# Ordering the first exponential after the last projection chunk, and a credit scheme for the result slots on the sync queue

A Trainium2 kernel in raw Bass, reviewed for correctness before it was run.

## The reference

~~~python
import numpy as np
import jax
import jax.numpy as jnp
def _softmax(x, axis=-1):
    return jax.nn.softmax(x, axis=axis)
def _gelu(x):
    return jax.nn.gelu(x, approximate=True)
def _silu(x):
    return jax.nn.silu(x)
def _sigmoid(x):
    return jax.nn.sigmoid(x)
def _layernorm(x, axis=-1, eps=1e-5):
    m = jnp.mean(x, axis=axis, keepdims=True)
    v = jnp.var(x, axis=axis, keepdims=True)
    return (x - m) / jnp.sqrt(v + eps)
def _scatter_add(tgt, idx, src, axis=0):
    return tgt.at[idx].add(src)
def _segment_sum(src, seg, n):
    return jax.ops.segment_sum(src, seg, n)
kernel_name = 'mk_conv_seq_d1_conv_nchw256_136b67'
def setup_inputs(seed: int = 0):
    np.random.seed(seed)
    _w = jnp.asarray
    def _rec_inputs():
        import jax
        import jax.numpy as jnp
        _gk = jax.random.key(seed)
        x = -0.0002928 + 1 * jax.random.normal(jax.random.fold_in(_gk, 1), (4, 256, 64, 64), jnp.float32)
        return x
    x = _rec_inputs()
    def _L0_conv_setup():
        import jax, jax.numpy as jnp
        import numpy as np
        B, C, H, W = (4, 256, 64, 64)
        CK = C // 8
        key = jax.random.key(seed)
        ks = jax.random.split(key, 9)
        s = 0.02
        return {'x': jax.random.normal(ks[0], (B, C, H, W), dtype=jnp.float32), 'Wq': jax.random.normal(ks[1], (CK, C), dtype=jnp.float32) * s, 'bq': jnp.zeros((CK,), dtype=jnp.float32), 'Wk': jax.random.normal(ks[2], (CK, C), dtype=jnp.float32) * s, 'bk': jnp.zeros((CK,), dtype=jnp.float32), 'Wv': jax.random.normal(ks[3], (C, C), dtype=jnp.float32) * s, 'bv': jnp.zeros((C,), dtype=jnp.float32), 'gamma': jnp.asarray(0.01, dtype=jnp.float32), 'Wf': jax.random.normal(ks[4], (C, 2 * C), dtype=jnp.float32) * s, 'bf': jnp.zeros((C,), dtype=jnp.float32)}
    _L0_conv_all = _L0_conv_setup()
    _L0_conv_in = {k: v for k, v in _L0_conv_all.items() if k in ('Wq', 'bq', 'Wk', 'bk', 'Wv', 'bv', 'gamma', 'Wf', 'bf', )}
    del _L0_conv_all
    return {
        "x": x,
        "L0_conv_Wq": _L0_conv_in["Wq"],
        "L0_conv_bq": _L0_conv_in["bq"],
        "L0_conv_Wk": _L0_conv_in["Wk"],
        "L0_conv_bk": _L0_conv_in["bk"],
        "L0_conv_Wv": _L0_conv_in["Wv"],
        "L0_conv_bv": _L0_conv_in["bv"],
        "L0_conv_gamma": _L0_conv_in["gamma"],
        "L0_conv_Wf": _L0_conv_in["Wf"],
        "L0_conv_bf": _L0_conv_in["bf"],
    }
def reference(x, L0_conv_Wq, L0_conv_bq, L0_conv_Wk, L0_conv_bk, L0_conv_Wv, L0_conv_bv, L0_conv_gamma, L0_conv_Wf, L0_conv_bf):
    import jax
    import jax.numpy as jnp
    def _L0_conv_ref(x, Wq, bq, Wk, bk, Wv, bv, gamma, Wf, bf):
        import jax, jax.numpy as jnp
        import numpy as np
        B, C, H, W = (4, 256, 64, 64)
        CK = C // 8
        b, c, h, w = x.shape
        n = h * w
        xf = x.reshape(b, c, n)
        q = jnp.einsum('oc,bcn->bon', Wq, xf) + bq[None, :, None]
        k = jnp.einsum('oc,bcn->bon', Wk, xf) + bk[None, :, None]
        v = jnp.einsum('oc,bcn->bon', Wv, xf) + bv[None, :, None]
        d_k = q.shape[1]
        att = jnp.einsum('bdi,bdj->bij', q, k) / jnp.sqrt(jnp.asarray(d_k, x.dtype))
        att = jax.nn.softmax(att, axis=-1)
        out = jnp.einsum('bcj,bij->bci', v, att).reshape(b, c, h, w)
        out = gamma * out
        cat = jnp.concatenate([out, x], axis=1)
        fused = jnp.einsum('oc,bchw->bohw', Wf, cat) + bf[None, :, None, None]
        return fused
    def _gn(v, G=32, eps=1e-5):
        B_, C_, H_, W_ = v.shape
        g = v.reshape(B_, G, C_ // G, H_, W_)
        m = jnp.mean(g, axis=(2, 3, 4), keepdims=True)
        s = jnp.var(g, axis=(2, 3, 4), keepdims=True)
        return ((g - m) / jnp.sqrt(s + eps)).reshape(v.shape)
    def _ln_c(v, eps=1e-6):
        m = jnp.mean(v, axis=1, keepdims=True)
        s = jnp.var(v, axis=1, keepdims=True)
        return (v - m) / jnp.sqrt(s + eps)
    def _ln_t(v, eps=1e-5):
        m = jnp.mean(v, axis=-1, keepdims=True)
        s = jnp.var(v, axis=-1, keepdims=True)
        return (v - m) / jnp.sqrt(s + eps)
    def _to_tokens(v):
        B_, C_, H_, W_ = v.shape
        return v.reshape(B_, C_, H_ * W_).transpose(0, 2, 1)
    def _from_tokens(t, like):
        B_, C_, H_, W_ = like.shape
        return t.transpose(0, 2, 1).reshape(B_, C_, H_, W_)
    x = _L0_conv_ref(x, L0_conv_Wq, L0_conv_bq, L0_conv_Wk, L0_conv_bk, L0_conv_Wv, L0_conv_bv, L0_conv_gamma, L0_conv_Wf, L0_conv_bf)
    return x
_drawn_inputs = setup_inputs
def setup_inputs(seed=0):
    import zlib
    import numpy as np
    out = dict(_drawn_inputs(seed))
    spreads = {'L0_conv_bq': (0.0, 2.0),
     'L0_conv_bk': (0.0, 2.0),
     'L0_conv_bv': (0.0, 2.0),
     'L0_conv_bf': (0.0, 0.1)}
    factors = {'L0_conv_Wq': 25.934, 'L0_conv_Wk': 25.584, 'L0_conv_Wv': 25.517}
    for name, (base, spread) in spreads.items():
        noise = np.random.default_rng([zlib.crc32(name.encode()), seed]).standard_normal(out[name].shape)
        drawn = base * np.exp(spread * noise) if base else spread * noise
        out[name] = jnp.asarray(drawn.astype(out[name].dtype))
    for name, factor in factors.items():
        out[name] = (out[name] * factor).astype(out[name].dtype)
    return out
~~~

## The kernel before

This version failed with a data race:

~~~text
RaceCondition: Single-core race (core 0)
WRITE(ps_p) without proper synchronization with prior op READ(ps_p) which is Activation instruction #94, but this WRITE is only synchronized with Activation instructions through #93.
Prior Instruction I-6147 : ACT Activation wait:S[conv_stored1]>=112 out=[dt.float32@conv_st_set+512:[[1024, 128], [1, 512]]] in=[dt.float32@ps_p_set+512:[[1024, 128], [1, 512]], dt.float32@bias_set+1:[[2, 128], [1, 1]], 1, 0] func=ActivationFunctionType.Identity  update:S[conv_done]++1
Current Instruction I-6150 : ACT Activation out=[dt.float32@ps_p_set:[[1024, 128], [1, 1024]]] in=[dt.float32@raw_set:[[12288, 128], [1, 1024]], 0, 0.1767766952966369, 0] func=ActivationFunctionType.Exp  update:S[p_done]++1
~~~

~~~python
import concourse.bass as bass
from concourse import mybir
from contextlib import ExitStack
F32 = mybir.dt.float32
F32R = mybir.dt.float32r
ALU = mybir.AluOpType
ACT = mybir.ActivationFunctionType
AX_X = mybir.AxisListType.X
P = 128
W = 512
def attention_conv(nc, x, wkqT, wv, wf1T, wf2T, vectors, out):
    IMAGES, C_IN, N = x.shape
    CK = wkqT.shape[1] // 2
    VECTORS = vectors.shape[1]
    KT = C_IN // P
    CHUNKS = N // W
    JT = N // P
    JC = W // P
    I = 256
    BLOCKS = N // I
    IT = I // P
    JQ = 4
    QUADS = JT // JQ
    STEPS = BLOCKS * QUADS
    SLOTS = 12
    AHEAD = 12
    HALVES = 2 * STEPS
    BANKS = 3
    CV = C_IN + 2
    OUTS = 3
    R3 = 3 * CK
    SCALE = float(CK) ** -0.5
    assert C_IN == KT * P == 2 * P and R3 == 96 and CHUNKS == 8 and BLOCKS == 16 and QUADS == 8 and OUTS == 3
    BETWEEN = {4: 8, 5: 9, 6: 10, 7: 11}
    MADE = {q: k for k, q in enumerate((0, 1, 2, 3, 8, 4, 9, 5, 10, 6, 7, 11))}
    USES = [len(range(r, BLOCKS, OUTS)) for r in range(OUTS)]
    x_v = x.rearrange("b (k p) n -> b p k n", p=P)
    out_v = out.rearrange("b (k p) n -> b p k n", p=P)
    conv_d = nc.dram_tensor("conv_d", (IMAGES, C_IN, N), F32, kind="Internal").ap()
    conv_v = conv_d.rearrange("b (k p) n -> b p k n", p=P)
    with ExitStack() as ctx:
        def sb(name, shape, dt):
            return ctx.enter_context(nc.sbuf_tensor(name, shape, dt))
        def sem(name):
            return ctx.enter_context(nc.semaphore(name))
        keys = sb("keys", [R3, N], F32R)
        queries = sb("queries", [R3, N], F32R)
        val_hi = sb("val_hi", [P, JT, CV], F32R)
        val_lo = sb("val_lo", [P, JT, C_IN], F32R)
        raw = sb("raw", [P, SLOTS, JQ, I], F32)
        hi = sb("hi", [P, 2, JQ * I], F32R)
        lo = sb("lo", [P, 2, JQ * I], F32R)
        xf = sb("xf", [P, 2, KT, W], F32)
        conv_st = sb("conv_st", [P, KT, W], F32)
        result = sb("result", [P, OUTS, KT, I], F32)
        o_norm = sb("o_norm", [P, IT, C_IN], F32)
        top = sb("top", [P, 2, JQ, I], F32)
        top_m = sb("top_m", [P, OUTS, I], F32)
        top_j = sb("top_j", [P, I], F32)
        top_col = sb("top_col", [P, IT], F32)
        top_wide = sb("top_wide", [P, IT, P], F32)
        inv = sb("inv", [P, IT], F32)
        ident = sb("ident", [P, P], F32)
        wvf_hi = sb("wvf_hi", [P, KT, C_IN], F32R)
        wvf_lo = sb("wvf_lo", [P, KT, C_IN], F32R)
        wf2_hi = sb("wf2_hi", [P, KT, C_IN], F32R)
        wf2_lo = sb("wf2_lo", [P, KT, C_IN], F32R)
        wkq_hi = sb("wkq_hi", [P, KT, 4, CK], F32R)
        wkq_lo = sb("wkq_lo", [P, KT, 4, CK], F32R)
        kq = sb("kq", [P, W], F32R)
        place_k = sb("place_k", [P, R3], F32R)
        place_q = sb("place_q", [P, R3], F32R)
        vec = sb("vec", [P, VECTORS], F32)
        bias = sb("bias", [P, KT], F32)
        bv_c, bf_c, gam = vec[:, 0:KT], vec[:, KT:2 * KT], vec[:, 2 * KT:2 * KT + 1]
        bkq = vec[:, 2 * KT + 1:2 * KT + 2]
        wv_raw = raw[:, 8, 0:2]
        wf1_raw = raw[:, 8, 2:4]
        wf2_raw = raw[:, 9, 0:2]
        wkq_raw = raw[:, 9, 2, 0:KT * 2 * CK].rearrange("p (k n) -> p k n", k=KT)
        ps_s = ctx.enter_context(nc.psum_tensor("ps_s", [P, BANKS, 2, I], F32))
        ps_p = ctx.enter_context(nc.psum_tensor("ps_p", [P, 2, W], F32))
        ps_t = ctx.enter_context(nc.psum_tensor("ps_t", [P, W], F32))
        ps_o = ctx.enter_context(nc.psum_tensor("ps_o", [P, 2, W], F32))
        wkq_loaded, wvf_loaded, wf2_loaded = sem("wkq_loaded"), sem("wvf_loaded"), sem("wf2_loaded")
        vec_loaded = sem("vec_loaded")
        wkq_hi_done, wf2_hi_done, wvf_hi_done = sem("wkq_hi_done"), sem("wf2_hi_done"), sem("wvf_hi_done")
        wkq_split, wf2_split, wvf_split = sem("wkq_split"), sem("wf2_split"), sem("wvf_split")
        wvf_ready, id_zeroed, id_made, ones_done = sem("wvf_ready"), sem("id_zeroed"), sem("id_made"), sem("ones_done")
        x_loaded = [sem(f"x_loaded{i}") for i in range(2)]
        x_hi_done, x_split = sem("x_hi_done"), sem("x_split")
        kq_ready, kq_hi_done, kq_split = sem("kq_ready"), sem("kq_hi_done"), sem("kq_split")
        k_placed, q_placed, k_out, q_out = sem("k_placed"), sem("q_placed"), sem("k_out"), sem("q_out")
        conv_ready, conv_done = sem("conv_ready"), sem("conv_done")
        conv_stored = [sem(f"conv_stored{i}") for i in range(2)]
        v_ready, v_hi_done, v_free = sem("v_ready"), sem("v_hi_done"), sem("v_free")
        s_ready, raw_done, max_done = sem("s_ready"), sem("raw_done"), sem("max_done")
        top_j_done, top_t_ready, top_col_done = sem("top_j_done"), sem("top_t_ready"), sem("top_col_done")
        top_wide_done, m_ready = sem("top_wide_done"), sem("m_ready")
        m_done, sub0_done = sem("m_done"), sem("sub0_done")
        sub_done, hi_done, p_done, lo_done, pv_done = (
            sem("sub_done"), sem("hi_done"), sem("p_done"), sem("lo_done"), sem("pv_done"))
        o_half_ready = sem("o_half_ready")
        inv_done, o_scaled, o_turned, finished = sem("inv_done"), sem("o_scaled"), sem("o_turned"), sem("finished")
        conv_loaded = [sem(f"conv_loaded{i}") for i in range(OUTS)]
        stored = [sem(f"stored{i}") for i in range(OUTS)]
        def span(c):
            return slice(c * W, (c + 1) * W)
        def snap(eng, value):
            return value if isinstance(value, int) else eng.snap(value)
        def images(eng, project, attend, finish_last):
            def project_image(b, first):
                for c in range(CHUNKS):
                    project(b, c, first)
            def attend_image(b, last_image):
                attend(b, 0, 0, last_image)
                with eng.Fori(0, 4) as t:
                    for k in range(1, 4):
                        attend(b, t * 3 + k, k % 3, last_image)
                for n in range(13, BLOCKS):
                    attend(b, n, n % 3, last_image)
            project_image(0, True)
            with eng.Fori(0, IMAGES - 1) as b:
                attend_image(b, False)
                project_image(b + 1, False)
            attend_image(IMAGES - 1, True)
            finish_last(IMAGES)
        block = ctx.enter_context(nc.Block())
        @block.sync
        def _(sp):
            def load_x(b, c):
                sp.dma_start(xf[:, c % 2], x_v[bass.ds(b, 1), :, :, span(c)].rearrange(
                    "b p k n -> p (b k) n")).then_inc(x_loaded[c % 2], 16)
            def store_conv(b, c):
                for ot in range(KT):
                    sp.wait_ge(conv_done, b * (2 * CHUNKS) + (2 * c + ot + 1))
                    sp.dma_start(conv_v[bass.ds(b, 1), :, ot, span(c)].rearrange("b p n -> p (b n)"),
                                 conv_st[:, ot]).then_inc(conv_stored[ot], 16)
            def load_conv(b, n):
                sp.dma_start(result[:, n % OUTS], conv_v[bass.ds(b, 1), :, :, n * I:(n + 1) * I].rearrange(
                    "b p k n -> p (b k) n")).then_inc(conv_loaded[n % OUTS], 16)
            def store(b, n):
                sp.wait_ge(finished, b * BLOCKS + (n + 1))
                sp.dma_start(out_v[bass.ds(b, 1), :, :, n * I:(n + 1) * I].rearrange("b p k n -> p (b k) n"),
                             result[:, n % OUTS]).then_inc(stored[n % OUTS], 16)
            def project_image(b):
                for c in range(CHUNKS):
                    if c + 2 < CHUNKS:
                        sp.wait_ge(x_split, b * CHUNKS + (c + 1))
                        load_x(b, c + 2)
                    store_conv(b, c)
            def attend_image(b, last_image):
                if not last_image:
                    for c in range(2):
                        sp.wait_ge(x_split, b * CHUNKS + (CHUNKS - 1 + c))
                        load_x(b + 1, c)
                for i in range(2):
                    sp.wait_ge(conv_stored[i], b * (16 * CHUNKS) + 16 * CHUNKS)
                for n in range(OUTS):
                    load_conv(b, n)
                all_stored = [snap(sp, b * (16 * uses) + 16 * uses) for uses in USES]
                for n in range(BLOCKS):
                    store(b, n)
                    if n + OUTS < BLOCKS:
                        sp.wait_ge(stored[n % OUTS], b * (16 * USES[n % OUTS]) + 16 * (n // OUTS + 1))
                        load_conv(b, n + OUTS)
                for i in range(OUTS):
                    sp.wait_ge(stored[i], all_stored[i])
            load_x(0, 0)
            sp.dma_start(vec[:], vectors).then_inc(vec_loaded, 16)
            sp.dma_start(wf2_raw, wf2T.rearrange("(k p) n -> p k n", p=P)).then_inc(wf2_loaded, 16)
            sp.dma_start(wv_raw, wv.rearrange("(k p) n -> p k n", p=P)).then_inc(wvf_loaded, 16)
            sp.dma_start(wf1_raw, wf1T.rearrange("(k p) n -> p k n", p=P)).then_inc(wvf_loaded, 16)
            load_x(0, 1)
            project_image(0)
            with sp.Fori(0, IMAGES - 1) as b:
                attend_image(b, False)
                project_image(b + 1)
            attend_image(IMAGES - 1, True)
        @block.tensor
        def _(pe):
            def fold_weights():
                pe.wait_ge(wvf_loaded, 32)
                pe.wait_ge(vec_loaded, 16)
                for ct in range(KT):
                    for k in range(KT):
                        nc.tensor.matmul(ps_o[:, ct, 0:C_IN], wv_raw[:, k, ct * P:(ct + 1) * P], wf1_raw[:, k, :],
                                         start=(k == 0), stop=(k == KT - 1))
                for ot in range(KT):
                    for k in range(KT):
                        last = nc.tensor.matmul(ps_s[:, 0, ot, 0:1], wf1_raw[:, k, ot * P:(ot + 1) * P], bv_c[:, k:k + 1],
                                                start=(k == 0), stop=(k == KT - 1))
                last.then_inc(wvf_ready, 1)
            def product3(dst, a_hi, a_lo, b_hi, b_lo, halfway=None):
                terms = [(a, b, k) for k in range(KT) for a, b in ((a_hi, b_hi), (a_hi, b_lo), (a_lo, b_hi))]
                for i, (a, b, k) in enumerate(terms):
                    if i == len(terms) // 2 and halfway:
                        halfway()
                    last = nc.tensor.matmul(dst, a(k), b(k), start=(i == 0), stop=(i == len(terms) - 1))
                return last
            def x_hi(c):
                return hi[:, c % 2].rearrange("p (k n) -> p k n", k=KT)
            def x_lo(c):
                return lo[:, c % 2].rearrange("p (k n) -> p k n", k=KT)
            def scores(base, made, bank, jq, n):
                for half in range(2):
                    h = 2 * made + half
                    if not isinstance(h, int) or h >= BANKS:
                        pe.wait_ge(max_done, base + (h - 2))
                    for jl in range(2):
                        j = jq * JQ + 2 * half + jl
                        last = nc.tensor.matmul(ps_s[:, (bank + half) % BANKS, jl], keys[:, j * P:(j + 1) * P],
                                                queries[:, bass.ds(n * I, I)], start=True, stop=True)
                    last.then_inc(s_ready, 1)
            def turn_top(B, done):
                if done is not None:
                    pe.wait_ge(finished, done)
                pe.wait_ge(top_j_done, B + 1)
                for i in range(IT):
                    last = nc.tensor.transpose(ps_t[:, i * P:(i + 1) * P], top_j[:, i * P:(i + 1) * P], ident[:])
                last.then_inc(top_t_ready, 1)
            def spread_top(B):
                pe.wait_ge(top_wide_done, B + 1)
                for i in range(IT):
                    last = nc.tensor.transpose(ps_t[:, I + i * P:I + (i + 1) * P], top_wide[:, i], ident[:])
                last.then_inc(m_ready, 1)
            def turn_out(B):
                pe.wait_ge(o_scaled, B * IT)
                for i in range(IT):
                    for k in range(KT):
                        last = nc.tensor.transpose(ps_t[:, k * I + i * P:k * I + (i + 1) * P],
                                                   o_norm[:, i, k * P:(k + 1) * P], ident[:])
                last.then_inc(o_turned, 1)
            def project(b, c, first):
                C = snap(pe, b * CHUNKS + c)
                start = first and c == 0
                finishing = not first and c == 0
                last_chunk = c == CHUNKS - 1
                def project_kq(c, C):
                    pe.wait_ge(x_split, C + 1)
                    product3(ps_p[:, 0], lambda k: wkq_hi[:, k], lambda k: wkq_lo[:, k],
                             lambda k: x_hi(c)[:, k, :], lambda k: x_lo(c)[:, k, :]).then_inc(kq_ready, 1)
                def place_kq():
                    pe.wait_ge(kq_split, C + 1)
                    nc.tensor.matmul(ps_p[0:R3, 0], place_k[:], kq[:], start=True, stop=True).then_inc(k_placed, 1)
                    if not start:
                        pe.wait_ge(conv_done, C * 2)
                    nc.tensor.matmul(ps_p[0:R3, 1], place_q[:], kq[:], start=True, stop=True).then_inc(q_placed, 1)
                def convolve(dst, ot, halfway=None):
                    product3(dst, lambda k: wf2_hi[:, k, ot * P:(ot + 1) * P],
                             lambda k: wf2_lo[:, k, ot * P:(ot + 1) * P],
                             lambda k: x_hi(c)[:, k, :], lambda k: x_lo(c)[:, k, :], halfway).then_inc(conv_ready, 1)
                def project_values(j):
                    if j % 2 == 0:
                        pe.wait_ge(v_free, C * 2 + (j // 2 + 1))
                    last = product3(ps_o[:, j // 2, (j % 2) * C_IN:(j % 2 + 1) * C_IN],
                                    lambda k: x_hi(c)[:, k, j * P:(j + 1) * P], lambda k: x_lo(c)[:, k, j * P:(j + 1) * P],
                                    lambda k: wvf_hi[:, k], lambda k: wvf_lo[:, k])
                    if j % 2:
                        last.then_inc(v_ready, 1)
                def early_scores(q):
                    scores(b * HALVES, MADE[q], 2 * MADE[q] % BANKS, q % QUADS, q // QUADS)
                if last_chunk:
                    place_kq()
                    project_values(0)
                    pe.wait_ge(k_out, C + 1)
                    early_scores(c)
                    project_values(1)
                    convolve(ps_p[:, 0], 0)
                    project_values(2)
                    project_values(3)
                    turn_top(b * BLOCKS, None)
                    early_scores(BETWEEN[c])
                    pe.wait_ge(q_out, C + 1)
                    convolve(ps_p[:, 1], 1, lambda: spread_top(b * BLOCKS))
                    return
                if start:
                    pe.wait_ge(wkq_split, 1)
                elif finishing:
                    pe.wait_ge(lo_done, b * STEPS)
                else:
                    pe.wait_ge(k_out, C)
                project_kq(c, C)
                if start:
                    fold_weights()
                    pe.wait_ge(wvf_split, 1)
                    pe.wait_ge(ones_done, 1)
                if finishing:
                    turn_out(b * BLOCKS)
                project_values(0)
                project_values(1)
                if start:
                    pe.wait_ge(wf2_split, 1)
                elif finishing:
                    pe.wait_ge(finished, b * BLOCKS)
                else:
                    pe.wait_ge(conv_done, C * 2)
                convolve(ps_t[:], 0, place_kq)
                project_values(2)
                project_values(3)
                pe.wait_ge(k_out, C + 1)
                if c == CHUNKS - 2:
                    project_kq(c + 1, C + 1)
                if c in BETWEEN:
                    early_scores(BETWEEN[c])
                pe.wait_ge(q_out, C + 1)
                convolve(ps_p[:, 1], 1)
                early_scores(c)
            def attend(b, n, r, last_image):
                B = snap(pe, b * BLOCKS + n)
                Q = snap(pe, B * QUADS)
                H = snap(pe, Q * 2)
                first, last_block = isinstance(n, int) and n == 0, isinstance(n, int) and n == BLOCKS - 1
                def scores_ahead(t):
                    if isinstance(n, int) and n * QUADS + t + AHEAD >= STEPS:
                        return
                    a = t + AHEAD
                    for half in range(2):
                        pe.wait_ge(max_done, H + (2 * a + half - 2))
                        for jl in range(2):
                            j = a % QUADS * JQ + 2 * half + jl
                            last = nc.tensor.matmul(ps_s[:, (2 * (QUADS * r + a) + half) % BANKS, jl],
                                                    keys[:, j * P:(j + 1) * P],
                                                    queries[:, bass.ds((n + a // QUADS) * I, I)], start=True, stop=True)
                        last.then_inc(s_ready, 1)
                def values(t, i, v, p, width, opens, closes):
                    for jl in range(JQ):
                        j = t * JQ + jl
                        last = nc.tensor.matmul(ps_o[:, i, 0:width], p[:, t % 2, jl * I + i * P:jl * I + (i + 1) * P],
                                                v[:, j, 0:width], start=opens and jl == 0, stop=closes and jl == JQ - 1,
                                                skip_group_check=True)
                    return last
                def lead(t, i):
                    if t == 0:
                        if first:
                            pe.wait_ge(v_free, b * (2 * CHUNKS) + (2 * CHUNKS + 1 + i))
                        else:
                            pe.wait_ge(o_scaled, B * IT + (i + 1 - IT))
                    values(t, i, val_hi, hi, CV, t == 0, False)
                    values(t, i, val_lo, hi, C_IN, False, False)
                def trail(t, i):
                    last = values(t, i, val_hi, lo, CV, False, t == QUADS - 1)
                    if i == IT - 1:
                        last.then_inc(pv_done, 1)
                    elif t == QUADS - 1:
                        last.then_inc(o_half_ready, 1)
                for t in range(QUADS):
                    pe.wait_ge(hi_done, Q + (t + 1))
                    lead(t, 0)
                    if t == 0:
                        scores_ahead(t)
                        pe.wait_ge(lo_done, Q + (t + 1))
                        trail(t, 0)
                        lead(t, 1)
                        trail(t, 1)
                    elif t == QUADS - 1:
                        pe.wait_ge(lo_done, Q + (t + 1))
                        trail(t, 0)
                        scores_ahead(t)
                        lead(t, 1)
                        trail(t, 1)
                    else:
                        lead(t, 1)
                        if t == 1 and not first:
                            pe.wait_ge(m_done, B + 1)
                            turn_out(B)
                        if t == 5 and not last_block:
                            spread_top(B + 1)
                        scores_ahead(t)
                        pe.wait_ge(lo_done, Q + (t + 1))
                        trail(t, 0)
                        trail(t, 1)
                        if t == 4 and not last_block:
                            turn_top(B + 1, None if first else B)
            def finish_last(b):
                turn_out(b * BLOCKS)
            images(pe, project, attend, finish_last)
        @block.scalar
        def _(act):
            act.dma_start(wkq_raw, wkqT.rearrange("(k p) n -> p k n", p=P)).then_inc(wkq_loaded, 16)
            act.wait_ge(id_made, 1)
            nc.scalar.activation(inv[:, 0:1], ident[:, 0:1], ACT.Exp)
            act.wait_ge(wkq_loaded, 16)
            nc.scalar.activation(wkq_hi[:].rearrange("p k (r u) c -> p k r (u c)", r=2),
                                 wkq_raw.unsqueeze(2).broadcast_to((P, KT, 2, 2 * CK)), ACT.Copy).then_inc(wkq_hi_done, 1)
            def split_x(b, c):
                act.wait_ge(x_loaded[c % 2], b * (8 * CHUNKS) + 16 * (c // 2 + 1))
                nc.scalar.activation(hi[:, c % 2], xf[:, c % 2].rearrange("p k n -> p (k n)"),
                                     ACT.Copy).then_inc(x_hi_done, 1)
            def keep_scores(base, made, bank, slot):
                for half in range(2):
                    act.wait_ge(s_ready, base + (2 * made + half + 1))
                    nc.scalar.activation(raw[:, slot, 2 * half:2 * half + 2], ps_s[:, (bank + half) % BANKS],
                                         ACT.Copy).then_inc(raw_done, 1)
            def keep_top(B, r):
                act.wait_ge(m_ready, B + 1)
                nc.scalar.activation(top_m[:, r], ps_t[:, I:2 * I], ACT.Copy).then_inc(m_done, 1)
            def project(b, c, first):
                C = snap(act, b * CHUNKS + c)
                start = first and c == 0
                finishing = not first and c == 0
                last_chunk = c == CHUNKS - 1
                def kq_hi(C):
                    act.wait_ge(kq_ready, C + 1)
                    nc.scalar.activation(kq[:], ps_p[:, 0], ACT.Identity, bias=bkq).then_inc(kq_hi_done, 1)
                def keys_out():
                    act.wait_ge(k_placed, C + 1)
                    nc.scalar.activation(keys[:, span(c)], ps_p[0:R3, 0], ACT.Copy).then_inc(k_out, 1)
                def queries_out():
                    act.wait_ge(q_placed, C + 1)
                    nc.scalar.activation(queries[:, span(c)], ps_p[0:R3, 1], ACT.Copy).then_inc(q_out, 1)
                def conv_out(src, ot):
                    act.wait_ge(conv_ready, C * 2 + (ot + 1))
                    if not start:
                        act.wait_ge(conv_stored[ot], C * 16)
                    nc.scalar.activation(conv_st[:, ot], src, ACT.Identity, bias=bias[:, ot:ot + 1]).then_inc(conv_done, 1)
                def values_out(h):
                    act.wait_ge(v_ready, C * 2 + (h + 1))
                    nc.scalar.activation(val_hi[:, c * JC + 2 * h:c * JC + 2 * h + 2, 0:C_IN],
                                         ps_o[:, h].rearrange("p (j c) -> p j c", j=2), ACT.Copy).then_inc(v_hi_done, 1)
                def early_scores(q):
                    keep_scores(b * HALVES, MADE[q], 2 * MADE[q] % BANKS, q)
                if last_chunk:
                    keys_out()
                    queries_out()
                    early_scores(c)
                    values_out(0)
                    conv_out(ps_p[:, 0], 0)
                    values_out(1)
                    early_scores(BETWEEN[c])
                    keep_top(b * BLOCKS, 0)
                    conv_out(ps_p[:, 1], 1)
                    act.wait_ge(sub0_done, b + 1)
                    exponentials(b * STEPS, 0, 0)
                    return
                if start:
                    split_x(0, 0)
                    act.wait_ge(wf2_loaded, 16)
                    nc.scalar.activation(wf2_hi[:], wf2_raw, ACT.Copy).then_inc(wf2_hi_done, 1)
                    act.wait_ge(vec_loaded, 16)
                kq_hi(C)
                if start:
                    act.wait_ge(wvf_ready, 1)
                    nc.scalar.activation(wvf_hi[:], ps_o[:, :, 0:C_IN], ACT.Copy, scale=gam).then_inc(wvf_hi_done, 1)
                    act.wait_ge(wvf_split, 1)
                if finishing:
                    act.wait_ge(pv_done, b * STEPS)
                elif not start:
                    act.wait_ge(conv_ready, C * 2)
                split_x(b, c + 1)
                values_out(0)
                keys_out()
                queries_out()
                conv_out(ps_t[:], 0)
                values_out(1)
                if c == CHUNKS - 2:
                    kq_hi(C + 1)
                if c in BETWEEN:
                    early_scores(BETWEEN[c])
                conv_out(ps_p[:, 1], 1)
                early_scores(c)
            def exponentials(Q, t, slot):
                p = t % 2
                nc.scalar.activation(hi[:, p], raw[:, slot].rearrange("p j i -> p (j i)"), ACT.Exp,
                                     scale=SCALE).then_inc(hi_done, 1)
                if not (isinstance(Q, int) and Q + t == 0):
                    act.wait_ge(lo_done, Q + t)
                nc.scalar.activation(ps_p[:].rearrange("p h n -> p (h n)"), raw[:, slot].rearrange("p j i -> p (j i)"),
                                     ACT.Exp, scale=SCALE).then_inc(p_done, 1)
            def attend(b, n, r, last_image):
                B = snap(act, b * BLOCKS + n)
                Q = snap(act, B * QUADS)
                H = snap(act, Q * 2)
                first, last_block = isinstance(n, int) and n == 0, isinstance(n, int) and n == BLOCKS - 1
                for t in range(QUADS):
                    if t < QUADS - 1 or not last_block:
                        if first and t == 0:
                            act.wait_ge(conv_ready, b * (2 * CHUNKS) + 2 * CHUNKS)
                        else:
                            act.wait_ge(pv_done, Q + t)
                        act.wait_ge(sub_done, Q + (t + 2))
                        exponentials(Q, t + 1, (QUADS * r + t + 1) % SLOTS)
                    elif not last_image:
                        act.wait_ge(pv_done, Q + t)
                        split_x(b + 1, 0)
                    if t == 5 and not last_block:
                        keep_top(B + 1, (r + 1) % OUTS)
                    if not (isinstance(n, int) and n * QUADS + t + AHEAD >= STEPS):
                        keep_scores(H, t + AHEAD, 2 * (QUADS * r + t + AHEAD) % BANKS, (QUADS * r + t) % SLOTS)
            images(act, project, attend, lambda b: None)
        @block.vector
        def _(dve):
            nc.vector.memset(val_hi[:, :, C_IN:CV].bitcast(F32), 1.0).then_inc(ones_done, 1)
            dve.wait_ge(wkq_hi_done, 1)
            nc.vector.tensor_tensor(wkq_lo[:].rearrange("p k (r u) c -> p k r (u c)", r=2),
                                    wkq_raw.unsqueeze(2).broadcast_to((P, KT, 2, 2 * CK)),
                                    wkq_hi[:].bitcast(F32).rearrange("p k (r u) c -> p k r (u c)", r=2),
                                    ALU.subtract).then_inc(wkq_split, 1)
            def setup_constants():
                for g, (from_k, from_q) in enumerate([(0, 1), (0, 3), (2, 1)]):
                    s = slice(g * CK, (g + 1) * CK)
                    nc.vector.tensor_copy(place_k[:, s], ident[:, from_k * CK:(from_k + 1) * CK])
                    nc.vector.tensor_copy(place_q[:, s], ident[:, from_q * CK:(from_q + 1) * CK])
            def setup_wf2():
                dve.wait_ge(wf2_hi_done, 1)
                nc.vector.tensor_tensor(wf2_lo[:], wf2_raw, wf2_hi[:].bitcast(F32), ALU.subtract).then_inc(wf2_split, 1)
            def setup_values():
                dve.wait_ge(wvf_hi_done, 1)
                nc.vector.scalar_tensor_tensor(wvf_lo[:], ps_o[:, :, 0:C_IN], gam, wvf_hi[:].bitcast(F32),
                                               ALU.mult, ALU.subtract)
                nc.vector.scalar_tensor_tensor(bias[:], ps_s[:, 0, 0:KT, 0], gam, bf_c, ALU.mult, ALU.add).then_inc(wvf_split, 1)
            dve.sem_inc(v_free, 2)
            def split_x(C, c):
                dve.wait_ge(x_hi_done, C + 1)
                nc.vector.tensor_tensor(lo[:, c % 2], xf[:, c % 2].rearrange("p k n -> p (k n)"), hi[:, c % 2].bitcast(F32),
                                        ALU.subtract).then_inc(x_split, 1)
            def fold_scores(base, made, bank, old, new):
                for half in range(2):
                    h = 2 * made + half
                    j2 = slice(2 * half, 2 * half + 2)
                    scores = ps_s[:, (bank + half) % BANKS]
                    dve.wait_ge(raw_done, base + (h + 1))
                    if old is None:
                        nc.vector.tensor_copy(top[:, new, j2], scores).then_inc(max_done, 1)
                    else:
                        dve.wait_ge(max_done, base + (h - 1))
                        nc.vector.tensor_tensor(top[:, new, j2], scores, top[:, old, j2], ALU.max).then_inc(max_done, 1)
            def reduce_top(folded):
                dve.wait_ge(max_done, folded)
                nc.vector.tensor_reduce(top_j[:].unsqueeze(2), top[:, 0].rearrange("p j i -> p i j"), AX_X,
                                        ALU.max).then_inc(top_j_done, 1)
            def widen_top(B):
                dve.wait_ge(top_t_ready, B + 1)
                turned = ps_t[:, 0:I].rearrange("p (i j) -> p i j", i=IT)
                nc.vector.tensor_reduce(top_col[:].unsqueeze(2), turned, AX_X, ALU.max).then_inc(top_col_done, 1)
                dve.wait_ge(top_col_done, B + 1)
                nc.vector.tensor_tensor(top_wide[:], turned, top_col[:].unsqueeze(2).broadcast_to((P, IT, P)),
                                        ALU.max).then_inc(top_wide_done, 1)
            def subtract_first(B):
                dve.wait_ge(m_done, B + 1)
                nc.vector.tensor_tensor(raw[:, 0], raw[:, 0], top_m[:, 0].unsqueeze(1).broadcast_to((P, JQ, I)),
                                        ALU.subtract).then_inc(sub0_done, 1)
            def split_p(Q, t):
                dve.wait_ge(p_done, Q + (t + 1))
                nc.vector.tensor_tensor(lo[:, t % 2], ps_p[:].rearrange("p h n -> p (h n)"), hi[:, t % 2].bitcast(F32),
                                        ALU.subtract).then_inc(lo_done, 1)
            def normalise(B, i, first=False):
                if i == 0:
                    dve.wait_ge(o_half_ready, B + 1)
                else:
                    dve.wait_ge(pv_done, B * QUADS + QUADS)
                nc.vector.reciprocal(inv[:, i:i + 1], ps_o[:, i, C_IN:C_IN + 1]).then_inc(inv_done, 1)
                dve.wait_ge(inv_done, B * IT + (i + 1))
                if i == 0 and not first:
                    dve.wait_ge(o_turned, B)
                nc.vector.tensor_scalar(o_norm[:, i], ps_o[:, i, 0:C_IN], inv[:, i:i + 1], None,
                                        ALU.mult).then_inc(o_scaled, 1)
            def add_conv(B, r, loaded):
                dve.wait_ge(o_turned, B + 1)
                dve.wait_ge(conv_loaded[r], loaded)
                nc.vector.tensor_tensor(result[:, r], ps_t[:].rearrange("p (k n) -> p k n", k=KT), result[:, r],
                                        ALU.add).then_inc(finished, 1)
            def finish_image(b):
                normalise(b * BLOCKS - 1, 1)
                add_conv(b * BLOCKS - 1, 0, b * (16 * USES[0]))
            def project(b, c, first):
                C = snap(dve, b * CHUNKS + c)
                start = first and c == 0
                finishing = not first and c == 0
                last_chunk = c == CHUNKS - 1
                def kq_lo(C):
                    dve.wait_ge(kq_hi_done, C + 1)
                    tail = kq[2 * CK:4 * CK]
                    nc.vector.scalar_tensor_tensor(tail, ps_p[2 * CK:4 * CK, 0], bkq[2 * CK:4 * CK], tail.bitcast(F32),
                                                   ALU.add, ALU.subtract).then_inc(kq_split, 1)
                def values_lo(h):
                    dve.wait_ge(v_hi_done, C * 2 + (h + 1))
                    j2 = slice(c * JC + 2 * h, c * JC + 2 * h + 2)
                    nc.vector.tensor_tensor(val_lo[:, j2, :], ps_o[:, h].rearrange("p (j c) -> p j c", j=2),
                                            val_hi[:, j2, 0:C_IN].bitcast(F32), ALU.subtract).then_inc(v_free, 1)
                def early_scores(q):
                    fold_scores(b * HALVES, MADE[q], 2 * MADE[q] % BANKS, None if q % QUADS == 0 else q // QUADS, q // QUADS)
                if last_chunk:
                    early_scores(c)
                    values_lo(0)
                    reduce_top(b * HALVES + 2 * MADE[c] + 2)
                    values_lo(1)
                    widen_top(b * BLOCKS)
                    early_scores(BETWEEN[c])
                    subtract_first(b * BLOCKS)
                    split_p(b * STEPS, 0)
                    return
                if start:
                    split_x(0, 0)
                    setup_wf2()
                    dve.wait_ge(id_made, 1)
                    setup_constants()
                if finishing:
                    normalise(b * BLOCKS - 1, 1)
                kq_lo(C)
                if start:
                    setup_values()
                if finishing:
                    add_conv(b * BLOCKS - 1, 0, b * (16 * USES[0]))
                split_x(C + 1, c + 1)
                values_lo(0)
                values_lo(1)
                if c == CHUNKS - 2:
                    kq_lo(C + 1)
                if c in BETWEEN:
                    early_scores(BETWEEN[c])
                early_scores(c)
            def attend(b, n, r, last_image):
                B = snap(dve, b * BLOCKS + n)
                Q = snap(dve, B * QUADS)
                H = snap(dve, Q * 2)
                first, last_block = isinstance(n, int) and n == 0, isinstance(n, int) and n == BLOCKS - 1
                for t in range(QUADS):
                    if t == 0 and not first:
                        normalise(B - 1, 1)
                    if t == 2 and not first:
                        before = (r + OUTS - 1) % OUTS
                        use = (n - 1) // OUTS if isinstance(n, int) else (n - 1 - before) // OUTS
                        add_conv(B - 1, before, b * (16 * USES[before]) + (use * 16 + 16))
                    if t == 4 and not last_block:
                        reduce_top(H + 2 * 2 * QUADS)
                    if t == 5 and not last_block:
                        widen_top(B + 1)
                    if t == QUADS - 1:
                        normalise(B, 0, first)
                    if t < QUADS - 1 or not last_block:
                        split_p(Q, t + 1)
                    elif not last_image:
                        split_x(snap(dve, b * CHUNKS + CHUNKS), 0)
                    if not (isinstance(n, int) and n * QUADS + t + AHEAD >= STEPS):
                        q = (t + AHEAD) % QUADS
                        old = None if q == 0 else 1 if first and t == 0 else 0
                        fold_scores(H, t + AHEAD, 2 * (QUADS * r + t + AHEAD) % BANKS, old, 0)
            images(dve, project, attend, finish_image)
        @block.gpsimd
        def _(pool):
            nc.gpsimd.memset(ident[:], 0.0).then_inc(id_zeroed, 1)
            pool.wait_ge(id_zeroed, 1)
            nc.gpsimd.affine_select(out=ident[:], in_=ident[:], compare_op=ALU.not_equal, fill=1.0, base=0,
                                    pattern=[[-1, P]], channel_multiplier=1).then_inc(id_made, 1)
            def subtract_top(r, slot):
                nc.gpsimd.tensor_tensor(raw[:, slot], raw[:, slot], top_m[:, r].unsqueeze(1).broadcast_to((P, JQ, I)),
                                        ALU.subtract).then_inc(sub_done, 1)
            def project(b, c, first):
                if c == CHUNKS - 1:
                    pool.wait_ge(m_done, b * BLOCKS + 1)
                    pool.sem_inc(sub_done, 1)
                    subtract_top(0, 1)
            def attend(b, n, r, last_image):
                B = snap(pool, b * BLOCKS + n)
                last_block = isinstance(n, int) and n == BLOCKS - 1
                for t in range(QUADS):
                    slot = (QUADS * r + t + 2) % SLOTS
                    if t < QUADS - 2:
                        subtract_top(r, slot)
                    elif not last_block:
                        if t == QUADS - 2:
                            pool.wait_ge(m_done, B + 2)
                        subtract_top((r + 1) % OUTS, slot)
            images(pool, project, attend, lambda b: None)
def kernel(**inputs):
    import numpy as np
    import concourse.bacc as bacc
    from concourse.bass_utils import run_bass_kernel_spmd
    x = np.asarray(inputs["x"])
    images, c, h, w = x.shape
    arg = {name.removeprefix("L0_conv_"): np.asarray(a) for name, a in inputs.items()}
    vectors = np.zeros((P, 2 * (c // P) + 2), np.float32)
    vectors[:, 0:c // P] = arg["bv"].reshape(-1, P).T
    vectors[:, c // P:2 * (c // P)] = arg["bf"].reshape(-1, P).T
    vectors[:, -2] = arg["gamma"]
    vectors[:, -1] = np.concatenate([arg["bk"], arg["bq"], arg["bk"], arg["bq"]])
    arrays = {
        "x": x.reshape(images, c, h * w),
        "wkqT": np.concatenate([arg["Wk"], arg["Wq"]]).T,
        "wv": arg["Wv"],
        "wf1T": arg["Wf"][:, :c].T, "wf2T": arg["Wf"][:, c:].T,
        "vectors": vectors,
    }
    arrays = {name: np.ascontiguousarray(a) for name, a in arrays.items()}
    nc = bacc.Bacc("TRN2", target_bir_lowering=False, num_devices=1)
    args = [nc.dram_tensor(name, a.shape, mybir.dt.from_np(a.dtype), kind="ExternalInput").ap()
            for name, a in arrays.items()]
    out = nc.dram_tensor("out", (images, c, h * w), F32, kind="ExternalOutput").ap()
    attention_conv(nc, *args, out)
    result = run_bass_kernel_spmd(nc, [arrays], core_ids=[0])
    return result.results[0]["out"].reshape(images, c, h, w)
~~~

## The change

The change makes the scalar engine wait for its own last convolution evacuation before it writes the probabilities of step 0 into `ps_p`, which closes the reported race. It also reworks the output slots on the sync queue. Each `stored` semaphore starts with a credit of 16, so `load_conv` itself waits until its slot is free. The sync queue therefore no longer drains all output stores at the end of each image, and one final wait covers the last stores.

~~~diff
--- before.py
+++ after.py
@@ -136,8 +136,9 @@
                     sp.wait_ge(conv_done, b * (2 * CHUNKS) + (2 * c + ot + 1))
                     sp.dma_start(conv_v[bass.ds(b, 1), :, ot, span(c)].rearrange("b p n -> p (b n)"),
                                  conv_st[:, ot]).then_inc(conv_stored[ot], 16)
             def load_conv(b, n):
+                sp.wait_ge(stored[n % OUTS], b * (16 * USES[n % OUTS]) + 16 * (n // OUTS + 1))
                 sp.dma_start(result[:, n % OUTS], conv_v[bass.ds(b, 1), :, :, n * I:(n + 1) * I].rearrange(
                     "b p k n -> p (b k) n")).then_inc(conv_loaded[n % OUTS], 16)
             def store(b, n):
                 sp.wait_ge(finished, b * BLOCKS + (n + 1))
@@ -157,16 +158,14 @@
                 for i in range(2):
                     sp.wait_ge(conv_stored[i], b * (16 * CHUNKS) + 16 * CHUNKS)
                 for n in range(OUTS):
                     load_conv(b, n)
-                all_stored = [snap(sp, b * (16 * uses) + 16 * uses) for uses in USES]
                 for n in range(BLOCKS):
                     store(b, n)
                     if n + OUTS < BLOCKS:
-                        sp.wait_ge(stored[n % OUTS], b * (16 * USES[n % OUTS]) + 16 * (n // OUTS + 1))
                         load_conv(b, n + OUTS)
-                for i in range(OUTS):
-                    sp.wait_ge(stored[i], all_stored[i])
+            for i in range(OUTS):
+                sp.sem_inc(stored[i], 16)
             load_x(0, 0)
             sp.dma_start(vec[:], vectors).then_inc(vec_loaded, 16)
             sp.dma_start(wf2_raw, wf2T.rearrange("(k p) n -> p k n", p=P)).then_inc(wf2_loaded, 16)
             sp.dma_start(wv_raw, wv.rearrange("(k p) n -> p k n", p=P)).then_inc(wvf_loaded, 16)
@@ -176,8 +175,10 @@
             with sp.Fori(0, IMAGES - 1) as b:
                 attend_image(b, False)
                 project_image(b + 1)
             attend_image(IMAGES - 1, True)
+            for i in range(OUTS):
+                sp.wait_ge(stored[i], IMAGES * (16 * USES[i]) + 16)
         @block.tensor
         def _(pe):
             def fold_weights():
                 pe.wait_ge(wvf_loaded, 32)
@@ -429,8 +430,9 @@
                     values_out(1)
                     early_scores(BETWEEN[c])
                     keep_top(b * BLOCKS, 0)
                     conv_out(ps_p[:, 1], 1)
+                    act.wait_ge(conv_done, C * 2 + 2)
                     act.wait_ge(sub0_done, b + 1)
                     exponentials(b * STEPS, 0, 0)
                     return
                 if start:
~~~

## The check

The check is the build for the chip, then a run in the instruction-level simulator with its race detector on. The run must end, and the outputs must be finite and agree with the reference within bounds. The ways it can end:

A. it passes
B. a data race: two accesses to the same memory (SBUF, PSUM or DRAM) that nothing orders, a PSUM bank conflict among them
C. a semaphore race: a wait that different increments can meet, or an increment or clear that is not ordered with a wait and can change what the wait sees
D. deadlock or hang: instructions wait on each other for ever, whether the build finds the cycle, the simulator stops, or the run times out
E. NaN or inf turns up in an output or on the way
F. wrong values: finite, but they differ from the reference by more than the check allows
G. a read of memory that was never written or still holds another tile's data, or an access out of bounds
H. the build refuses the kernel: no space, an operand or instruction that the hardware rules do not allow, or a check of the builder such as low-precision accumulation
I. the chip stops the program with an error

## The review, before the run

**The reported race.** `conv_out(ps_p[:, 1], 1)` reads `ps_p` and increments `conv_done`. The second Exp of `exponentials(b * STEPS, 0, 0)` overwrites both banks of `ps_p`.
- With C = 8b+7, `act.wait_ge(conv_done, C * 2 + 2)` asks for 16b+16. That is exactly the count after this read, and only ScalarE increments the semaphore.
- The wait follows the producing instruction, so it cannot hang.
- The PE writes to `ps_p` are covered through `conv_ready`, and DVE's `kq_lo` read through `kq_split` and PE.

**Credits on `stored`.** USES is [6, 5, 5].
- Load n of image b waits for 16·b·USES + 16·(n//3 + 1). Minus the credit, that is b·USES + n//3 finished stores of the slot, which are all its earlier users.
- Loads 0, 1 and 2 of the next image wait for stores 15, 13 and 14 of the previous one.
- Each semaphore has one store in flight, so partial increments cannot meet a later wait.
- The last wait is 4·16·USES + 16, which is 400, 336 and 336.
- The `sem_inc` comes first in SP's stream, and SP passes the ≥16 wait before it issues any store. The Trainium skill page on DMA says a DMA semaphore should be dedicated and zero at first use. The credit departs from that, but the arithmetic stays exact.

**Image boundary without the drain.** `store(15)` needs `finished`, which DVE raises in chunk 0 of the next projection. Chunks 0 and 1 of x are already loaded and SP owes nothing else before then, so there is no cycle. After its store a slot of `result` is rewritten first by `load_conv`, and `add_conv` waits `conv_loaded` for that load.

**Attention loop, which the earlier run barely reached.**
- `raw`: step s uses slot s % 12, and 8r ≡ 8n mod 12 holds. `keep_scores` overwrites the slot after ScalarE has waited `lo_done` Q+t+1, which implies both Exps of that step. Pool's `m_done` wait covers every score of its block.
- `sub_done`: one `sem_inc`, one subtract in projection and 126 in attention give 128 per image.
- `ps_s`: bank h % 3 is rewritten after `max_done` h−2, and the fold itself waits `raw_done`. Across images `lo_done` covers it.
- `ps_p`: Exp of step t+1 waits `lo_done` Q+t+1. The next projection waits `lo_done` b·STEPS.
- `ps_t`: `finished`, `top_wide_done` and `m_done` separate its users.
- `ps_o`: `o_scaled` 2B−1 and 2B release the two banks. `v_free` starts at 2 and gains 16 per image.
- `hi`/`lo`: `pv_done` Q+t frees the buffer of step t−1.
- `o_norm`, `inv` and `top_j` have chains through PE.

**Least trusted place.** In DVE's t == 4, `reduce_top` reads `top[:, 0]`. Then `split_p` runs, and the fold with q = 0 does `tensor_copy(top[:, new, j2], scores)` into the same bytes.
- `raw_done` H+33 leads back to PE's `max_done` H+30, and `p_done` Q+6 leads back to `lo_done` Q+5. Both precede the reduction.
- `top_j_done` is waited on only by PE, later in its t = 4.
- So this write-after-read is held by DVE program order alone. The earlier report shows the detector flagging that kind of hazard on ScalarE.
- In-order execution makes it harmless to the values, and the rest of the attention loop is chained with care, but no line closes it.

**Numerics, shapes and build.** The arithmetic is untouched. The new expressions have forms already built, and the previous version reached simulation.

Chances: A 57%, B 30%, C 4%, D 2%, E 1%, F 2%, G 1%, H 2%, I 1%.

Forecast: A

## The result

The version failed with a data race.

~~~text
RaceCondition: Single-core race (core 0)
WRITE(top) without proper synchronization with prior op READ(top) which is DVE instruction #85, but this WRITE is only synchronized with DVE instructions through #84.
Prior Instruction I-8228 : DVE TensorReduce wait:S[max_done]>=R[DVE_tmp_8222] out=[dt.float32@top_j_set:[[256, 128], [1, 256]]] in=[dt.float32@top_set:[[2048, 128], [1, 256], [256, 4]]] op=AluOpType.max axis=AxisListType.X  update:S[top_j_done]++1
Current Instruction I-8236 : DVE TensorCopy wait:S[raw_done]>=R[DVE_tmp_8233] out=[dt.float32@top_set:[[2048, 128], [1, 512]]] in=[dt.float32@ps_s_set+1024:[[1536, 128], [1, 512]]]  update:S[max_done]++1
~~~

## The repair

A later version passed the same check. Against the failing version:

~~~diff
--- before.py
+++ after.py
@@ -637,6 +637,8 @@
                     if not (isinstance(n, int) and n * QUADS + t + AHEAD >= STEPS):
                         q = (t + AHEAD) % QUADS
                         old = None if q == 0 else 1 if first and t == 0 else 0
+                        if q == 0:
+                            dve.wait_ge(top_j_done, B + 2)
                         fold_scores(H, t + AHEAD, 2 * (QUADS * r + t + AHEAD) % BANKS, old, 0)
             images(dve, project, attend, finish_image)
         @block.gpsimd
~~~

## Why

The fault is in the DVE part of `attend`, in lines the change did not touch. At t == 4 the vector engine runs, in this order:

- `reduce_top(H + 2 * 2 * QUADS)`, a reduction that reads all of `top[:, 0]`;
- `split_p(Q, t + 1)`;
- `fold_scores(...)` with `t + AHEAD` = 16. Then q = 16 % 8 = 0, so `old` is None, and the first instruction is `tensor_copy(top[:, new, j2], scores)` with `new` = 0. It writes half of the bytes the reduction reads.

The instruction numbers can be counted out, with compute instructions numbered from 1.

- Setup and chunk 0 of the first image issue 18: memset, `wkq_lo`, `split_x`, `wf2_lo`, six placement copies, `kq_lo`, two in `setup_values`, `split_x`, two `values_lo` and two folds.
- Chunks 1 to 3 issue six each (36). Chunks 4 and 5 issue eight each (52). Chunk 6 issues nine (61) and chunk 7 eleven (72).
- Block 0 then issues three per step for t = 0 to 3, which reaches 84.

So #85 is the `TensorReduce` of block 0 at t = 4, and #84 is the second fold of t = 3. The operands agree. `ps_s_set+1024` is bank 2, and 2·(8·0 + 16) % 3 = 2 for half 0 with r = 0. `top_set` without an offset is `top[:, 0, 0:2]`.

The detector then asks what orders the copy behind #85.

- `reduce_top` itself waits `max_done` at H+32, which covers DVE through #84.
- `p_done` Q+6, awaited by `split_p`, leads back only to `lo_done` Q+5, from t = 3.
- `raw_done` H+33 leads back to PE's `max_done` wait for H+30, reached by the second fold of t = 2.
- The reduction announces itself through `top_j_done`. PE waits for it in `turn_top`, after its scores for this step, and DVE hears back through `top_t_ready` only in `widen_top` at t == 5.

The newest covered instruction is therefore #84, as the message says.

The projection does not have this gap. There `widen_top` comes before the next write to `top[:, 0]`, and the folds in between write `top[:, 1]`.

The earlier `ps_p` report did not recur, so `act.wait_ge(conv_done, C * 2 + 2)` closed that race and let the run go further. The credit scheme on `stored` has nothing to do with this failure.

The repair adds `dve.wait_ge(top_j_done, B + 2)` when q == 0, so only at t = 4. Each image raises `top_j_done` once in its projection and once in each of blocks 0 to 14, which is 16 per image. After the reduction of block n the count is 16b + 1 + (n + 1) = B + 2, exactly the value awaited. The second half's copy follows the same wait.

The wait holds the copy until the reduction has completed, so it supplies a real order and does not merely silence the check. It cannot hang, because the reduction stands earlier in the same queue. In block 14 the fold is skipped, so the wait is not needed there. Every repair line belongs to this race, and the later version passed the whole check.

The evidence does not show whether this version's values were right, since the run stopped here.

## On a chip

Probably only the checker objects. The Trainium skill's VectorE page measures stale reads after writes on this engine and reports that one intervening instruction removes them; here `split_p` stands between the read and the overwrite, but the page measures no write after read, so harm on the chip is neither shown nor fully excluded. By the code, a wrong maximum would shift numerator and denominator alike and cancel unless an exponential overflowed or underflowed.

## The review in hindsight

The review named the exact place and cause: `reduce_top` reading `top[:, 0]`, then the q = 0 `tensor_copy` into the same bytes. It traced both wait chains correctly, to `max_done` H+30 and `lo_done` Q+5, and saw that `top_j_done` comes back to DVE too late. It still chose A over B.

The step that went wrong is "In-order execution makes it harmless to the values, and the rest of the attention loop is chained with care, but no line closes it." Harmlessness to the values does not answer a check that runs with the race detector on. The care taken elsewhere in the loop says nothing about this pair.

The review had the deciding evidence in its own words: "The earlier report shows the detector flagging that kind of hazard on ScalarE." That report is also a write after a read, both on one in-order engine, with no wait between them that covers the read. The code shows the same convention on DVE, as in `dve.wait_ge(max_done, base + (h - 1))` and `dve.wait_ge(inv_done, B * IT + (i + 1))`, where the engine waits on its own semaphore. Once no line closed the pair, B was the forecast.

## What to carry to other kernels

When a race report is repaired and the run goes further, look for the same kind of pair on every engine in code the earlier run had not reached. In these runs the detector did not accept program order on one engine as ordering a read before a later overwrite, on ScalarE or on VectorE. For each buffer that is reduced and then restarted, find the wait that the overwriting engine itself has passed and check by its count that it covers the last read. A completion signal that returns one step after the overwrite does not help.
